# A change to a kernel

A Trainium2 kernel in raw Bass. Each change is traced through the code before it is run; then its result is given, and at the end why.

## The inputs

The reference program's inputs, by name, type and shape:

~~~text
L0_attn_x: float32 [1, 2048, 512]
L0_attn_w_qkv: float32 [1536, 512]
L0_attn_b_qkv: float32 [1536]
L0_attn_w_out: float32 [512, 512]
L0_attn_b_out: float32 [512]
L0_ffn_gate_W_packed: int32 [4096, 256]
L0_ffn_gate_scales: float32 [4096, 16]
L0_ffn_up_W_packed: int32 [4096, 256]
L0_ffn_up_scales: float32 [4096, 16]
L0_ffn_down_W_packed: int32 [512, 2048]
L0_ffn_down_scales: float32 [512, 128]
~~~

## The kernel

This version passes the check below. Parts that the changes do not touch are left out, as marked.

~~~python
from contextlib import ExitStack
import concourse.bass as bass
from concourse import mybir
ALU = mybir.AluOpType
ACT = mybir.ActivationFunctionType
AX = mybir.AxisListType
F32 = mybir.dt.float32
F32R = mybir.dt.float32r
F16 = mybir.dt.float16
BF16 = mybir.dt.bfloat16
I32 = mybir.dt.int32
P = 128
TOKENS = 2048
D = 512
KT = D // P
TB = 512
NTB = TOKENS // TB
# ... lines 18 to 21 left out
NPIECE = 3
GATE, UP, DOWN = 0, 1, 2
FP4_BLOCK = 32
SCALE_ROWS = 8
# ... lines 26 to 33 stand in the diff
GELU_A = 0.044715
GELU_C = 0.7978845608028654
FFN_BACK = CODE * CODE * CODE * 0.25
MASKED = -1e30
def f32(ap):
    return ap.bitcast(F32)
def cols(i, n):
    return slice(i * n, (i + 1) * n)
def split_products(pe, out, w_high, w_low, x_high, x_low, first, last):
    pe.matmul(out, w_high, x_high, start=first, stop=False, skip_group_check=True)
    pe.matmul(out, w_high, x_low, start=False, stop=False, skip_group_check=True)
    return pe.matmul(out, w_low, x_high, start=False, stop=last, skip_group_check=True)
QUARTERS = TB // P
def quarter(j):
    return slice(j * HD, (j + 1) * HD)
class NormConstants:
    def __init__(self, nc, ctx):
        self.averager = ctx.enter_context(nc.sbuf_tensor("averager", [P, HD], F32))
        self.eps = ctx.enter_context(nc.sbuf_tensor("eps", [P, 1], F32))
        self.spreaders = ctx.enter_context(nc.sbuf_tensor("spreaders", [P, QUARTERS, P], F32))
        self.mean = ctx.enter_context(nc.sbuf_tensor("mean", [P, P], F32))
        self.std = ctx.enter_context(nc.sbuf_tensor("std", [P, P], F32))
        self.ready = ctx.enter_context(nc.semaphore("constants_ready"))
    def fill(self, dve):
# ... lines 58 to 61 left out
        for j in range(QUARTERS):
            dve.memset(self.spreaders[j * HD:j * HD + 1, j, :], 1.0).then_inc(self.ready, 1)
    def wait(self, engine):
        engine.wait_ge(self.ready, 3 + QUARTERS)
class Norm:
    def __init__(self, nc, ctx, tag, x, x_high, x_low, centred, squares, constants, mean_bank, var_bank, x_loaded):
        def sem(name):
            return ctx.enter_context(nc.semaphore(f"{tag}_{name}"))
# ... lines 70 to 87 left out
    def quarter_sums(self, pe, bank, tile, k):
        for j in range(QUARTERS):
            last = pe.matmul(bank[quarter(j), 0:P], self.averager[:], tile[:, cols(j, P)],
                             start=(k == 0), stop=(k == KT - 1), skip_group_check=True)
        return last
    def spread(self, pe, bank, quarters):
        for j in range(QUARTERS):
            last = pe.matmul(bank[:, cols(j, P)], self.spreaders[:, j, :], quarters[:], start=True, stop=True,
                             skip_group_check=True)
        return last
    def sums(self, pe, tb):
# ... lines 99 to 102 left out
        for k in range(KT):
            last = self.quarter_sums(pe, self.mean_bank[tb % 2], self.x[:, k, cols(tb, TB)], k)
        last.then_inc(self.sums_ready, 1)
    def take_mean(self, act, tb):
# ... lines 107 to 109 left out
        act.activation(self.mean[:], self.mean_bank[tb % 2][:, 0:P], ACT.Copy).then_inc(self.mean_taken, 1)
    def spread_mean(self, pe, tb):
        pe.wait_ge(self.mean_taken, tb + 1)
        self.spread(pe, self.mean_bank[tb % 2], self.mean).then_inc(self.mean_ready, 1)
# ... lines 114 to 127 left out
    def variance(self, pe, tb):
        if tb >= 2:
            pe.wait_ge(self.normed_ready, KT * (tb - 1))
        for k in range(KT):
            pe.wait_ge(self.squares_ready, KT * tb + k + 1)
            last = self.quarter_sums(pe, self.var_bank[tb % 2], self.squares[:, k, :], k)
        last.then_inc(self.variance_ready, 1)
# ... lines 135 to 140 left out
    def invert(self, dve, tb):
        dve.wait_ge(self.std_ready, tb + 1)
        dve.reciprocal(self.std[:], self.std[:]).then_inc(self.rstd_ready, 1)
    def spread_inverse(self, pe, tb):
        pe.wait_ge(self.rstd_ready, tb + 1)
        self.spread(pe, self.var_bank[tb % 2], self.std).then_inc(self.spread_ready, 1)
    def scale(self, dve, tb):
        dve.wait_ge(self.spread_ready, tb + 1)
        for k in range(KT):
            tile = self.centred[tb % 2][:, k, :]
            dve.tensor_tensor(tile, tile, self.var_bank[tb % 2], ALU.mult).then_inc(self.normed_ready, 1)
# ... lines 152 to 156 left out
    def low(self, pool, tb):
        for k in range(KT):
            pool.wait_ge(self.high_ready, KT * tb + k + 1)
            pool.tensor_tensor(self.x_low[:, k, cols(tb, TB)], self.centred[tb % 2][:, k, :],
                               f32(self.x_high[:, k, cols(tb, TB)]), ALU.subtract).then_inc(self.low_ready, 1)
def ffn(nc, tag, x, bank, constants, packed, scales, x_in, x_out):
    with ExitStack() as ctx:
        def sb(name, shape, dtype):
            return ctx.enter_context(nc.sbuf_tensor(f"{tag}_{name}", shape, dtype))
        def sem(name):
            return ctx.enter_context(nc.semaphore(f"{tag}_{name}"))
# ... lines 168 to 173 left out
        with ExitStack() as overlaid:
            def norm_sb(name, shape):
                return overlaid.enter_context(nc.sbuf_tensor(f"{tag}_{name}", shape, F32))
# ... lines 177 to 209 left out
        block = ctx.enter_context(nc.Block())
        @block.sync
        def _(sp):
# ... lines 213 to 217 left out
            if x_in is not None:
                sp.dma_start(x[:, :, cols(0, TB)], x_in[:, :, cols(0, TB)]).then_inc(x_loaded[0], 16)
            for piece in range(NPIECE):
                load_words(0, piece)
            if x_in is not None:
                for tb in range(1, NTB):
                    sp.dma_start(x[:, :, cols(tb, TB)], x_in[:, :, cols(tb, TB)]).then_inc(x_loaded[tb], 16)
# ... lines 225 to 228 left out
            if x_out is not None:
                for tb in range(NTB):
                    for k in range(KT):
                        st = NTB * (NGROUP - 1) + tb
                        sp.wait_ge(down_free, KT * st + KT + k + 1)
                        sp.dma_start(x_out[:, k, cols(tb, TB)], x[:, k, cols(tb, TB)]).then_inc(stored, 16)
                sp.wait_ge(stored, 16 * NTB * KT)
        @block.tensor
        def _(pe):
            def gate_up_part(gg, s, tb, m, piece, first=False, norm=False):
# ... lines 239 to 243 left out
                for k in range(KT):
# ... lines 245 to 248 left out
                    last = split_products(
# ... lines 250 to 252 left out
                if piece == UP:
                    last.then_inc(gate_up_ready, 1)
# ... lines 255 to 260 left out
            def down(gg, s, tb):
# ... lines 262 to 264 left out
                for k in range(KT):
                    pe.wait_ge(down_free, 32 * gg + (16 * s + 4 * tb + k + 1))
                    for m in range(2):
                        last = split_products(
# ... lines 269 to 271 left out
                    last.then_inc(down_ready, 1)
# ... lines 273 to 321 left out
        def _(dve):
            def unpack(gg, s, piece, first=False):
# ... lines 324 to 342 left out
                dve.tensor_tensor(weight[:, q % 2, :, :], halves,
                                  word_scales[:, piece, :].unsqueeze(1).broadcast_to([P, 2, PIECE]),
                                  ALU.mult).then_inc(weight_ready, 1)
# ... lines 346 to 361 left out
            def add_down(gg, s, tb):
                for k in range(KT):
                    dve.wait_ge(down_ready, 32 * gg + (16 * s + 4 * tb + k + 1))
                    dve.scalar_tensor_tensor(out=x[:, k, cols(tb, TB)], in0=down_bank[k],
                                             scalar=FFN_BACK, in1=x[:, k, cols(tb, TB)],
                                             op0=ALU.mult, op1=ALU.add).then_inc(down_free, 1)
# ... lines 368 to 419 left out
        def _(act):
# ... lines 421 to 425 left out
            def gelu_tiles(gg, s, tb, tiles=range(2), after_down=None):
                for m in tiles:
# ... lines 428 to 436 left out
                    act.activation(inner[:, tb % 2, m, 0, :], product[m], ACT.Copy).then_inc(inner_high_ready, 1)
# ... lines 438 to 484 left out
        def _(pool):
# ... lines 486 to 519 left out
            gelu_tiles(0, 1, 0)
            group(0, 1, False)
            with pool.Fori(1, NGROUP // 2 - 1) as gg:
                group(gg, 0, False)
# ... lines 524 to 556 stand in the diff
         for item in [("chunk", t)] + ([("rows", ROWS_AT[t])] if t in ROWS_AT else [])]
# ... lines 558 to 563 stand in the diff
        return ITEMS_BEFORE.index(item)
    return len(ITEMS_BEFORE) + len(ITEMS) * during + ITEMS.index(item)
def item_at(place):
    if place < len(ITEMS_BEFORE):
# ... lines 568 to 572 left out
class Heads:
    STACK = 3 * HD
    ROWS = STACK + 2
    LOAD = 7 * 16
    def __init__(self, nc, ctx, max_bank, qk_parts, v_parts):
        def sb(name, shape, dtype):
            return ctx.enter_context(nc.sbuf_tensor(name, shape, dtype))
        def sem(name):
            return ctx.enter_context(nc.semaphore(name))
        self.queries, self.keys, self.values = [], [], []
        with ExitStack() as overlaid:
            self.norm_centred = overlaid.enter_context(nc.sbuf_tensor("qkv_centred", [P, 2, KT, TB], F32))
        self.add_slot(nc, ctx)
        self.max_bank, self.qk_parts, self.v_parts = max_bank, qk_parts, v_parts
# ... lines 587 to 592 stand in the diff
        self.key_mask = sb("key_mask", [P, P], F32)
        self.query_mask = sb("query_mask", [P, TB], F32)
        self.masked = sb("masked", [P, 2, TB], F32)
        self.token = sb("token", [P, len(DIAGONAL)], F32)
        self.key_mask_b = sb("key_mask_b", [P, P], BF16)
        with ExitStack() as overlaid:
            self.wv = overlaid.enter_context(nc.sbuf_tensor("wv", [P, KT, D], F32))
# ... lines 600 to 605 stand in the diff
        self.max_scores_ready = sem("max_scores_ready")
        self.max_taken = sem("max_taken")
        self.max_steps = sem("max_steps")
        self.max_parts_ready = sem("max_parts_ready")
        self.rows_in_bank = sem("rows_in_bank")
        self.rows_ready = sem("rows_ready")
    def add_slot(self, nc, ctx):
# ... lines 613 to 622 stand in the diff
                         self.qk_parts[part, bass.ds(h * HD, HD), :]).then_inc(self.loaded[i], 16)
# ... lines 624 to 630 stand in the diff
        if before < 0:
            return
        (kind, j), s = item_at(before)
        if kind == "chunk":
            pe.wait_ge(self.max_taken, 120 * hp + (SLOTS * s + j + 1))
        else:
            pe.wait_ge(self.rows_ready, 12 * hp + (NTB * s + RANK[j] + 1))
    def max_chunk(self, pe, hp, s, m):
# ... lines 639 to 643 left out
        width = TB if c < b else (qt % 4 + 1) * P
        out = self.max_bank[max_bank_of(s, ("chunk", m))]
        last = pe.matmul(out[:, 0:width], self.queries[i][0:self.STACK, cols(qt, P)],
                         self.keys[i][0:self.STACK, c * TB:c * TB + width], start=True, stop=True,
                         skip_group_check=True)
        last.then_inc(self.max_scores_ready, 1)
    def rows(self, pe, hp, s, b, alone=False):
        pe.wait_ge(self.max_parts_ready, 12 * hp + (4 * s + RANK[b] + 1))
        if not alone:
            self.wait_for_max_bank(pe, hp, s, ("rows", b))
        for j in range(4):
            last = pe.matmul(self.max_bank[max_bank_of(s, ("rows", b))][0:2, cols(j, P)],
                             self.max_parts[:, b % 2, j, :], self.ident_r[:],
                             start=True, stop=True, skip_group_check=True)
        last.then_inc(self.rows_in_bank, 1)
    def take_max(self, dve, hp, s, m):
        b, qt, c = CHUNKS[m]
        dve.wait_ge(self.max_scores_ready, 120 * hp + (SLOTS * s + m + 1))
        width = TB if c < b else (qt % 4 + 1) * P
# ... lines 663 to 666 left out
        else:
            d = DIAGONAL.index(m)
            if d >= 2:
                dve.wait_ge(self.max_taken, 120 * hp + (SLOTS * s + DIAGONAL[d - 2] + 1))
            elif s >= 1:
                dve.wait_ge(self.max_taken, 120 * hp + (SLOTS * (s - 1) + DIAGONAL[d - 2] + 1))
# ... lines 673 to 676 left out
    def split_max(self, dve, hp, s, b):
        n = 4 * s + RANK[b]
        dve.wait_ge(self.max_taken, 120 * hp + (SLOTS * s + LAST_CHUNK[b] + 1))
# ... lines 680 to 688 left out
    def store_rows(self, act, hp, s, b):
        act.wait_ge(self.rows_in_bank, 12 * hp + (4 * s + RANK[b] + 1))
        act.activation(self.queries[s % 3][self.STACK:self.ROWS, cols(b, TB)],
                       self.max_bank[max_bank_of(s, ("rows", b))][0:2, :], ACT.Copy).then_inc(self.rows_ready, 1)
FIRST_MAXIMA = 2 * NTB + 7
LEFT_TO_LAST = 3
def head_items_after(ep, s, tb):
    steps = 2 * KT * NTB - FIRST_MAXIMA
# ... lines 697 to 701 left out
def project_in(nc, x, bank, constants, w_v, b_v, w_qk, b_qk, qk_parts, v_parts, heads):
    with ExitStack() as ctx:
        def sb(name, shape, dtype):
            return ctx.enter_context(nc.sbuf_tensor(name, shape, dtype))
        def sem(name):
            return ctx.enter_context(nc.semaphore(name))
        ITEM_BANKS = 4
# ... lines 709 to 736 left out
        block = ctx.enter_context(nc.Block())
        @block.sync
        def _(sp):
# ... lines 740 to 756 left out
            for i in range(ITEM_BANKS):
                sp.wait_ge(stored[i], 16 * (TT + 2 * NTB) // ITEM_BANKS)
# ... lines 759 to 767 left out
            for s in range(ITEM_BANKS):
                sp.wait_ge(stored[s], 16 * (TT + NTILES * NTB) // ITEM_BANKS)
        @block.tensor
        def _(pe):
            def value_items(tts):
                for tt in tts:
# ... lines 774 to 776 left out
                    for k in range(KT):
# ... lines 778 to 783 left out
                        last = pe.matmul(bank[tt % ITEM_BANKS], x_high[:, k, cols(tt, P)], wv_low[:, k, :],
                                         start=False, stop=(k == KT - 1))
                    last.then_inc(item_ready, 1)
# ... lines 787 to 809 left out
            value_items(range(10, TT))
            for ep in range(NTILES // 2):
                for s in range(2):
                    pe.wait_ge(wt_low_ready, 2 * ep + (s + 1))
                    for tb in range(NTB):
                        pe.wait_ge(full_ready, 8 * ep + (TT + 4 * s + tb - ITEM_BANKS + 1))
                        for k in range(KT):
                            last = split_products(pe, bank[tb], wt_high[s][:, k, :], wt_low[s][:, k, :],
                                                  x_high[:, k, cols(tb, TB)], x_low[:, k, cols(tb, TB)],
                                                  k == 0, k == KT - 1)
                        last.then_inc(item_ready, 1)
# ... lines 821 to 827 stand in the diff
        @block.vector
        def _(dve):
            def value_items(tts):
                for tt in tts:
# ... lines 832 to 834 left out
                    dve.tensor_tensor(f32(parts[:, tt % ITEM_BANKS, 0, :]), bank[tt % ITEM_BANKS], v_bias[:],
                                      ALU.add)\
# ... lines 837 to 860 left out
            dve.tensor_copy(heads.ident_r[:], heads.ident[:]).then_inc(heads.constants_ready, 1)
            dve.tensor_copy(heads.ident_b[:], heads.ident[:]).then_inc(heads.constants_ready, 1)
            dve.tensor_copy(heads.key_mask_b[:], heads.key_mask[:]).then_inc(heads.constants_ready, 1)
# ... lines 864 to 879 left out
        def _(act):
            def tile_high(ep, s):
                act.wait_ge(item_ready, 8 * ep + (TT + 4 * (s - 1)))
                act.activation(wt_high[s][:], wt[:, bass.ds(2 * ep + s, 1), :, :].rearrange("p o k c -> p (o k) c"),
                               ACT.Copy).then_inc(wt_high_ready, 1)
            def pair(ep, last_pair):
# ... lines 886 to 900 left out
            act.activation(wv_high[:], wv[:], ACT.Copy).then_inc(wv_high_ready, 1)
# ... lines 902 to 914 left out
            act.activation(wt_high[0][:], wt[:, 0, :, :], ACT.Copy).then_inc(wt_high_ready, 1)
# ... lines 916 to 920 left out
        def _(pool):
# ... lines 922 to 927 left out
            def pair(ep, last_pair):
# ... lines 929 to 953 left out
            with pool.Fori(0, NTILES // 2 - 1) as ep:
                pair(ep, False)
            pair(NTILES // 2 - 1, True)
HPT = P // HD
EARLY_HEADS = range(0, HEADS - HPT)
# ... lines 959 to 977 stand in the diff
            return ctx.enter_context(nc.sbuf_tensor(name, shape, dtype))
        def sem(name):
            return ctx.enter_context(nc.semaphore(name))
        self.wo_high = sb("wo_high", [P, KT, D], F32R)
        with ExitStack() as overlaid:
            self.wo = overlaid.enter_context(nc.sbuf_tensor("wo", [P, KT, D], F32))
        self.wo_low = sb("wo_low", [P, KT, D], F32R)
        self.out_bias = sb("out_bias", [P, KT], F32)
        self.inverse_all = sb("inverse_all", [P, HEADS * TOKENS // P], F32)
        with ExitStack() as overlaid:
            self.from_heads = overlaid.enter_context(nc.sbuf_tensor("from_heads", [P, UNITS, TB], F32))
        self.normed_low = sb("normed_low", [P, UNITS, TB], F32R)
        self.normed_high = sb("normed_high", [P, UNITS, TB], F32R)
        self.inverse = sb("inverse", [P, UNITS, TB], F32)
        self.last_inverse = sb("last_inverse", [P, TB], F32)
# ... lines 993 to 999 left out
        self.unit_loaded = [sem(f"unit_loaded{i}") for i in range(UNITS)]
        self.scaled = sem("scaled")
        self.last_inverse_ready = sem("last_inverse_ready")
# ... lines 1003 to 1010 left out
    def rows(self, n):
        return P - HD if STEPS[n][1] == LATE_K else P
def load_from_heads(queue, o, o_heads, n):
    b, k = STEPS[n]
    queue.dma_start(o.from_heads[0:o.rows(n), n % UNITS, :], o_heads[k * P:k * P + o.rows(n), cols(b, TB)])\
         .then_inc(o.unit_loaded[n % UNITS], 16)
def load_inverse(queue, o, inverses, n):
    b, k = STEPS[n]
    heads = o.rows(n) // HD
    queue.dma_start(o.inverse[0:o.rows(n), n % UNITS, :],
                    inverses[k * HPT:k * HPT + heads, cols(b, TB)].unsqueeze(1).broadcast_to([heads, HD, TB]))\
         .then_inc(o.unit_loaded[n % UNITS], 16)
def move_sums(queue, o, dram, heads, to_chip, moved):
    tile, per_row = o.inverse_tile(heads)
    rows = dram[heads[0]:heads[-1] + 1].rearrange("h t -> (h t)").rearrange("(a t) -> a t", t=per_row)
    queue.dma_start(tile if to_chip else rows, rows if to_chip else tile).then_inc(moved, 16)
def attention(nc, x, bank, o_heads, sums, inverses, w_out, b_out, heads, o):
    with ExitStack() as ctx:
        def sb(name, shape, dtype):
            return ctx.enter_context(nc.sbuf_tensor(name, shape, dtype))
        def sem(name):
            return ctx.enter_context(nc.semaphore(name))
# ... lines 1033 to 1065 stand in the diff
            store(HEADS - 4, 0)
            heads.load(sp, HEADS - 1, 0)
            wait_for_stores(len(EARLY_HEADS))
            move_sums(sp, o, sums, EARLY_HEADS, True, o.sums_loaded)
            for n in range(UNITS):
                load_from_heads(sp, o, o_heads, n)
            store(HEADS - 4, 1)
# ... lines 1073 to 1075 left out
            for n in range(UNITS):
                load_inverse(sp, o, inverses, n)
            store(HEADS - 4, 2)
            wait_for_stores(LAST)
            move_sums(sp, o, sums, LATE_HEADS, True, o.sums_loaded)
# ... lines 1081 to 1083 left out
            for n in range(UNITS, len(STEPS)):
                sp.wait_ge(o.tile_done, KT * (n - UNITS + 1))
                load_from_heads(sp, o, o_heads, n)
                load_inverse(sp, o, inverses, n)
        @block.tensor
        def _(pe):
# ... lines 1090 to 1101 stand in the diff
                width = (b + 1) * TB - q0
                last = pe.matmul(score_bank_of(s, u)[:, 0:width], keys[i][0:ROWS, cols(kt, P)],
                                 queries[i][0:ROWS, q0:q0 + width], start=True, stop=(kt < 4 * b),
                                 skip_group_check=True)
                if kt < 4 * b:
                    last.then_inc(scores_ready, 1)
            def masks(s, u):
# ... lines 1109 to 1130 stand in the diff
                    of, u = divmod(t + AHEAD, SLOTS)
                    scores(hp, s + of, u)
                    masks_of(s + of, u, False)
                    heads.max_chunk(pe, hp, s + 1, t)
                    if t in ROWS_AT:
# ... lines 1136 to 1143 stand in the diff
                first = g == 0 and n == 0 or g > 0 and n == LAST_OF_GROUP[g - 1] + 1
                pe.wait_ge(o.scaled_low, n + 1)
                if n == 0:
                    pe.wait_ge(o.wo_low_ready, 1)
                    pe.wait_ge(heads.max_taken, SLOTS * HEADS)
                    pe.wait_ge(heads.rows_ready, NTB * HEADS)
                for f in range(KT):
                    if first and g >= 1 and g != 6:
                        pe.wait_ge(o.x_updated, KT * (5 if g == 7 else g - 1) + f + 1)
                    split_products(pe, bank[f if g == 6 else 4 + f], o.wo_high[:, k, cols(f, P)],
                                   o.wo_low[:, k, cols(f, P)], o.normed_high[:, n % UNITS, :],
                                   o.normed_low[:, n % UNITS, :], first, n == LAST_OF_GROUP[g])\
                        .then_inc(o.tile_done, 1)
            def last_head(hp):
                for t in range(SLOTS):
                    u = t + AHEAD
                    if u < SLOTS:
                        scores(hp, 0, u)
                        masks_of(0, u, False)
                    if t in ROWS_AT and ROWS_AT[t] in OWN_ROWS:
                        heads.rows(pe, hp, 0, ROWS_AT[t], alone=True)
                    if u < SLOTS:
                        masks_of(0, u, True)
# ... lines 1167 to 1180 stand in the diff
            last_head(HEADS // 3)
        @block.vector
        def _(dve):
            def head(hp, s):
                for m in range(SLOTS):
                    heads.take_max(dve, hp, s + 1, m)
                    if m == LAST_CHUNK[CHUNKS[m][0]]:
                        heads.split_max(dve, hp, s + 1, CHUNKS[m][0])
            heads.fill_ones(dve, 2)
            def scale(n):
# ... lines 1191 to 1207 stand in the diff
                if g == 0:
                    dve.wait_ge(o.bias_loaded, 16)
                for f in range(KT):
                    dve.wait_ge(o.tile_done, KT * n + f + 1)
                    tile = x[:, f, cols(b, TB)]
                    product = bank[f if g == 6 else 4 + f]
                    if k == LATE_K:
                        dve.tensor_tensor(tile, product, tile, ALU.add).then_inc(o.x_updated, 1)
                    else:
                        dve.scalar_tensor_tensor(out=tile, in0=product, scalar=o.out_bias[:, f:f + 1], in1=tile,
                                                 op0=ALU.add, op1=ALU.add).then_inc(o.x_updated, 1)
            def invert(hs, moved):
# ... lines 1220 to 1226 stand in the diff
            head(HEADS // 3 - 1, 1)
            invert(EARLY_HEADS, 1)
            head(HEADS // 3 - 1, 2)
            for n in range(6):
                scale(n)
            invert(LATE_HEADS, 2)
            scale(6)
            scale(7)
# ... lines 1235 to 1246 stand in the diff
            scale(14)
            scale(15)
            update(4)
            last_head_out(1)
            last_head_out(0)
            update(5)
            update(6)
# ... lines 1254 to 1275 stand in the diff
                    exps(hp, s + of, u)
                    if t in ROWS_AT:
                        heads.store_rows(act, hp, s + (ROWS_AT[t] not in OWN_ROWS), ROWS_AT[t])
                    if t % BATCH == BATCH - 1:
                        take_outs(hp, s, t)
            def high(n):
                act.wait_ge(o.scaled, scaled_at(n))
                act.activation(o.normed_high[:, n % UNITS, :], o.from_heads[:, n % UNITS, :], ACT.Copy)\
                   .then_inc(o.scaled_high, 1)
# ... lines 1285 to 1301 stand in the diff
            act.wait_ge(o.wo_loaded, 16)
            act.activation(o.wo_high[:], o.wo[:], ACT.Copy).then_inc(o.wo_high_ready, 1)
# ... lines 1304 to 1312 stand in the diff
                pool.wait_ge(o.scaled_high, n + 1)
                pool.tensor_tensor(o.normed_low[:, n % UNITS, :], o.from_heads[:, n % UNITS, :],
                                   f32(o.normed_high[:, n % UNITS, :]), ALU.subtract).then_inc(o.scaled_low, 1)
def attend(nc, x, bank, constants, w_v, b_v, w_qk, b_qk, w_out, b_out, qk_parts, v_parts, o_heads, sums, inverses):
    with ExitStack() as ctx:
        heads = Heads(nc, ctx, bank[4:8], qk_parts, v_parts)
        project_in(nc, x, bank, constants, w_v, b_v, w_qk, b_qk, qk_parts, v_parts, heads)
        o = OutProjection(nc, ctx)
        attention(nc, x, bank, o_heads, sums, inverses, w_out, b_out, heads, o)
def build(nc, x_in, packed, scales, w_v, b_v, w_qk, b_qk, w_out, b_out, out):
    def scratch(name, shape):
        return nc.dram_tensor(name, shape, F32, kind="Internal").ap()
    qk_parts = scratch("qk_parts", (2, 2 * D, TOKENS))
    v_parts = scratch("v_parts", (HEADS, P, TT, HD))
    o_heads = scratch("o_heads", (D, TOKENS))
    sums = scratch("sums", (HEADS, TOKENS))
    inverses = scratch("inverses", (HEADS, TOKENS))
    with ExitStack() as ctx:
        x = ctx.enter_context(nc.sbuf_tensor("x", [P, KT, TOKENS], F32))
        psum = ctx.enter_context(nc.psum_tensor("psum", [P, 8, TB], F32))
        bank = [psum[:, i, :] for i in range(8)]
        constants = NormConstants(nc, ctx)
        ffn(nc, "ffn1", x, bank, constants, packed, scales, x_in, None)
        attend(nc, x, bank, constants, w_v, b_v, w_qk, b_qk, w_out, b_out, qk_parts, v_parts, o_heads, sums, inverses)
# ... lines 1337 to 1385 left out
~~~

## The check

Each version is built for the chip and then run in the instruction-level simulator with its race detector on. The run must end, and the outputs must be finite and agree with the reference within bounds. A version can fail by a data race, a semaphore race, a deadlock, NaN or inf, wrong values, a read of memory that it has not written, or a refusal by the build. The simulator fills memory that was never written with NaN and refuses most reads of bytes that still belong to an earlier tile.

## Change 1, to the kernel above

~~~diff
--- before.py
+++ after.py
@@ -26,8 +26,6 @@
 HEADS = 16
 HD = D // HEADS
 TT = TOKENS // P
-VCOLS = HD + 1
-LANE = 64
 SM_SCALE = 1.0 / float(HD) ** 0.5
 EPS = 1e-5
 CODE = 2.0 ** 14
@@ -524,33 +522,22 @@
                 group(gg, 1, False)
             group(NGROUP // 2 - 1, 0, False)
             group(NGROUP // 2 - 1, 1, True)
-def tiles_of_block(b):
-    diagonal = [4 * b + 3 - j for j in range(4)]
-    if b < 2:
-        return list(range(4 * b + 4))
-    spread = [kt for j in range(4) for kt in (2 * j, 2 * j + 1, diagonal[j])]
-    return spread + list(range(8, 4 * b))
-LANES = [[(b, kt) for b in lane for kt in tiles_of_block(b)] for lane in ((3, 0), (2, 1))]
-TILES = [tile for pair in zip(*LANES) for tile in pair]
 BLOCKS = (3, 2, 1, 0)
+TILES = [(b, kt) for b in BLOCKS for kt in range(4 * b + 4)]
 RANK = {b: BLOCKS.index(b) for b in BLOCKS}
 CHUNKS = [(b, qt, c) for b in BLOCKS for qt in range(4 * b, 4 * b + 4) for c in range(b + 1)]
 SLOTS = len(TILES)
 FIRST_OF_BLOCK = [[tile[0] for tile in TILES].index(b) for b in BLOCKS]
-LAST_OF_BLOCK = [max(t for t in range(SLOTS) if TILES[t][0] == b) for b in BLOCKS]
 LAST_CHUNK = {b: max(m for m in range(SLOTS) if CHUNKS[m][0] == b) for b in BLOCKS}
-LANE_OF = {b: lane for lane in range(2) for b, _ in LANES[lane]}
-OUTS = [(2,), (3,), (1, 0)]
-OUT_DONE = [max(t for t in range(SLOTS) if TILES[t][0] in blocks) for blocks in OUTS]
-OUTS_BEFORE = {3: 0, 2: 0, 1: 1, 0: 2}
+OUT_DONE = [max(t for t in range(SLOTS) if TILES[t][0] == b) for b in BLOCKS]
+NOUT = len(BLOCKS)
 SCORE_BANKS = 3
 BATCH = 4
 AHEAD = BATCH
-RING = 2 * BATCH
+RING = 3 * BATCH
 DIAGONAL_TILES = [t for t in range(SLOTS) if TILES[t][1] >= 4 * TILES[t][0]]
-ORDER = [t for j in range(0, SLOTS, BATCH)
-         for t in sorted(range(j, j + BATCH), key=lambda t: (t in DIAGONAL_TILES, t not in DIAGONAL_TILES and t % 2, t))]
-FIRST_SCORE = [u for u in range(SLOTS) if TILES[ORDER[u]][0] not in [TILES[t][0] for t in ORDER[:u]]]
+BATCHES = SLOTS // BATCH
+QUADS = [i for i in range(BATCHES) if BATCH * i not in DIAGONAL_TILES]
 ROWS_AT = {3: 0, 19: 3, 31: 2, 39: 1}
 OWN_ROWS = (0,)
 ITEMS = [item for t in range(SLOTS)
@@ -558,6 +545,20 @@
 ITEMS_BEFORE = [item for item in ITEMS if item[0] == "chunk" or item[1] not in OWN_ROWS]
 MAX_BANKS = 4
 DIAGONAL = [m for m in range(SLOTS) if CHUNKS[m][2] == CHUNKS[m][0]]
+def rows_of_values(q):
+    return quarter(QUARTERS - 1 - q)
+def rows_of_sums(q, last_head):
+    return rows_of_values(q) if last_head else quarter(q)
+def diagonal_rounds():
+    for r in range(BATCH + 1):
+        for lane in range(QUARTERS):
+            q = QUARTERS - 1 - lane
+            if r <= q:
+                yield "values", q, r
+            else:
+                yield "sums", lane, r - q - 1
+def out_columns(b):
+    return cols(RANK[b] % 2, 2 * P)
 def place_of(s, item):
     during = s if item[0] == "rows" and item[1] in OWN_ROWS else s - 1
     if during < 0:
@@ -587,6 +588,7 @@
         self.chunk_max = sb("chunk_max", [P, 2, 4, NTB], F32)
         self.minus_max = sb("minus_max", [P, 2, 4], F32)
         self.max_parts = sb("max_parts", [P, 2, 4, 2], F32R)
+        self.ones = sb("ones", [P, HD], F32)
         self.ident = sb("ident", [P, P], F32)
         self.ident_r = sb("ident_r", [P, P], F32R)
         self.ident_b = sb("ident_b", [P, P], BF16)
@@ -600,6 +602,7 @@
             self.wv_high = overlaid.enter_context(nc.sbuf_tensor("wv_high", [P, KT, D], F32R))
             self.wv_low = overlaid.enter_context(nc.sbuf_tensor("wv_low", [P, KT, D], F32R))
         self.add_slot(nc, ctx)
+        self.left_free = sb("left_free", [P, TB], F32)
         self.filled = sem("filled")
         self.constants_ready = sem("heads_constants_ready")
         self.loaded = [sem(f"head_loaded{i}") for i in range(3)]
@@ -613,10 +616,11 @@
         i = len(self.queries)
         self.queries.append(ctx.enter_context(nc.sbuf_tensor(f"queries{i}", [self.ROWS, TOKENS], F32R)))
         self.keys.append(ctx.enter_context(nc.sbuf_tensor(f"keys{i}", [self.ROWS, TOKENS], F32R)))
-        self.values.append(ctx.enter_context(nc.sbuf_tensor(f"values{i}", [P, TT, LANE], F32)))
+        self.values.append(ctx.enter_context(nc.sbuf_tensor(f"values{i}", [P, TT, HD], F32)))
     def fill_ones(self, engine, i):
         engine.memset(f32(self.keys[i][self.STACK:self.ROWS, :]), 1.0).then_inc(self.constants_ready, 1)
-        engine.memset(self.values[i][:, :, HD:LANE], 1.0).then_inc(self.constants_ready, 1)
+        if i == 0:
+            engine.memset(self.ones[:], 1.0).then_inc(self.constants_ready, 1)
     def load(self, sp, h, i):
         for part, row in ((0, 0), (1, HD), (0, 2 * HD)):
             sp.dma_start(f32(self.queries[i][row:row + HD, :]),
@@ -624,7 +628,7 @@
         for part, row in ((0, 0), (0, HD), (1, 2 * HD)):
             sp.dma_start(f32(self.keys[i][row:row + HD, :]),
                          self.qk_parts[part, bass.ds(h * HD + D, HD), :]).then_inc(self.loaded[i], 16)
-        sp.dma_start(self.values[i][:, :, 0:HD],
+        sp.dma_start(self.values[i][:],
                      self.v_parts[bass.ds(h, 1)].rearrange("o p t c -> (o p) t c")).then_inc(self.loaded[i], 16)
     def wait_for_max_bank(self, pe, hp, s, item):
         before = place_of(s, item) - MAX_BANKS
@@ -821,7 +825,7 @@
                         for kind, j in head_items_after(ep, s, tb):
                             if kind == "chunk":
                                 if j == 0:
-                                    pe.wait_ge(heads.constants_ready, 7)
+                                    pe.wait_ge(heads.constants_ready, 6)
                                 heads.max_chunk(pe, 0, 0, j)
                             else:
                                 heads.rows(pe, 0, 0, j)
@@ -959,19 +963,19 @@
 LATE_HEADS = range(HEADS - HPT, HEADS - 1)
 LAST = HEADS - 1
 LATE_K = KT - 1
-STEPS = [(b, k) for b in (2, 3, 1) for k in range(LATE_K)] + [(2, LATE_K), (3, LATE_K)]
+STEPS = [(b, k) for b in (3, 2, 1) for k in range(LATE_K)] + [(3, LATE_K), (2, LATE_K)]
 STEPS += [(0, k) for k in range(LATE_K)] + [(1, LATE_K), (0, LATE_K)]
 STEPS_AT = {1: [0], 2: [1], 3: [2], 4: [3], 5: [4], 6: [5], 7: [6, 7], 8: [8, 9], 9: [10]}
 BEHIND = range(11, len(STEPS))
 UNITS = 8
 LAST_OF_GROUP = [2, 5, 8, 9, 10, 13, 14, 15]
-LAST_HEAD_OUT = (2, 3, 1, 0)
-SCALED = [0, 1, 2, 3, 4, 5, 6, 7, 8, 9, "block 2", 10, 11, 12, "block 3", 13, 14, 15, "block 1", "block 0"]
+LAST_HEAD_OUT = (3, 2, 1, 0)
+SCALED = [0, 1, 2, 3, 4, 5, 6, 7, 8, 9, "block 3", 10, 11, 12, "block 2", 13, 14, 15, "block 1", "block 0"]
 def group_of(n):
     return min(g for g in range(len(LAST_OF_GROUP)) if n <= LAST_OF_GROUP[g])
 def scaled_at(n):
     b, k = STEPS[n]
-    return SCALED.index(f"block {b}" if k == LATE_K else n) + 1
+    return QUARTERS * (SCALED.index(f"block {b}" if k == LATE_K else n) + 1)
 class OutProjection:
     def __init__(self, nc, ctx):
         def sb(name, shape, dtype):
@@ -1033,33 +1037,36 @@
         heads.add_slot(nc, ctx)
         ROWS, queries, keys, values = heads.ROWS, heads.queries, heads.keys, heads.values
         probs = sb("probs", [P, RING, TB], F32)
-        heads_out = sb("heads_out", [P, 2, TB], F32)
-        start = sb("start", [P, 4], F32)
+        heads_out = sb("heads_out", [P, NOUT, 2, P], F32)
+        quads = sb("quads", [P, 2, TB], F32)
+        start = sb("start", [P, 7], F32)
         score_bank, out_bank = bank[0:SCORE_BANKS], bank[SCORE_BANKS]
         scores_ready = sem("scores_ready")
         probs_ready = sem("probs_ready")
         out_ready = sem("out_ready")
         out_free = sem("out_free")
-        out_stored = [sem(f"out_stored{e}") for e in range(len(OUTS))]
+        out_stored = [sem(f"out_stored{e}") for e in range(NOUT)]
+        quad_steps = sem("quad_steps")
+        quads_met = sem("quads_met")
         block = ctx.enter_context(nc.Block())
         @block.sync
         def _(sp):
-            def store(h0, s, outs=range(len(OUTS))):
-                for e in outs:
-                    sp.wait_ge(out_free, 3 * h0 + (3 * s + e + 1 + 3))
-                    for b in OUTS[e]:
-                        row = LANE_OF[b] * LANE
-                        sp.dma_start(o_heads[bass.ds(h0 * HD + s * HD, HD), cols(b, TB)],
-                                     heads_out[row:row + HD, e // 2, :]).then_inc(out_stored[e], 16)
-                        sp.dma_start(sums[bass.ds(h0 + s, 1), cols(b, TB)],
-                                     heads_out[row + HD:row + VCOLS, e // 2, :]).then_inc(out_stored[e], 16)
+            def store(h0, s):
+                for e in range(NOUT):
+                    b = BLOCKS[e]
+                    sp.wait_ge(out_free, NOUT * h0 + (NOUT * s + e + 1 + 2))
+                    for q in range(QUARTERS):
+                        sp.dma_start(o_heads[bass.ds(h0 * HD + s * HD, HD), b * TB + q * P:b * TB + (q + 1) * P],
+                                     heads_out[rows_of_values(q), e, 0, :]).then_inc(out_stored[e], 16)
+                    sp.dma_start(sums[bass.ds(h0 + s, 1), cols(b, TB)].rearrange("o (q t) -> (o q) t", q=QUARTERS),
+                                 heads_out[0:P:HD, e, 1, :]).then_inc(out_stored[e], 16)
             def wait_for_stores(heads_stored):
-                for e in range(len(OUTS)):
-                    sp.wait_ge(out_stored[e], 32 * len(OUTS[e]) * (heads_stored + 1))
+                for e in range(NOUT):
+                    sp.wait_ge(out_stored[e], 80 * (heads_stored + 1))
             heads.load(sp, 2, 2)
             sp.dma_start(o.wo[:], w_out).then_inc(o.wo_loaded, 16)
             sp.dma_start(o.out_bias[:], b_out).then_inc(o.bias_loaded, 16)
-            with sp.Fori(0, HEADS // 3 - 1) as hp:
+            for hp in range(HEADS // 3 - 1):
                 for s in range(3):
                     store(3 * hp, s)
                     heads.load(sp, 3 * hp + (s + 3), s)
@@ -1090,12 +1097,12 @@
             def score_bank_of(s, u):
                 return score_bank[(SLOTS * s + u) % SCORE_BANKS]
             def scores(hp, s, u, first=False):
-                b, kt = TILES[ORDER[u]]
+                b, kt = TILES[u]
                 i = s % 3
-                if u in FIRST_SCORE:
+                if u in FIRST_OF_BLOCK:
                     pe.wait_ge(heads.rows_ready, 12 * hp + (4 * s + RANK[b] + 1))
                     if s == 2 and u == 0:
-                        pe.wait_ge(heads.constants_ready, 9)
+                        pe.wait_ge(heads.constants_ready, 7)
                 if not (first and u < SCORE_BANKS):
                     pe.wait_ge(probs_ready, 120 * hp + (SLOTS * s + u - SCORE_BANKS + 1))
                 q0 = max(b * TB, kt * P)
@@ -1109,22 +1116,49 @@
                 for v in (u - 1, u):
                     pe.matmul(score_bank_of(s, v)[:, 0:P], heads.ident_b[:], heads.key_mask_b[:],
                               start=False, stop=True, skip_group_check=True).then_inc(scores_ready, 1)
-            def with_values(hp, s, t, columns=VCOLS):
+            def value_lane(s, t, q):
                 b, kt = TILES[t]
-                i = s % 3
-                if t in FIRST_OF_BLOCK:
-                    pe.wait_ge(out_free, 9 * hp + (3 * s + OUTS_BEFORE[b] + 3))
-                if t % BATCH == 0:
-                    pe.wait_ge(probs_ready, 120 * hp + (SLOTS * s + t + BATCH))
-                off = max(0, kt * P - b * TB)
-                row = t % 2 * LANE
-                last = pe.matmul(out_bank[row:row + columns, off:TB], values[i][:, kt, 0:columns],
-                                 probs[:, (SLOTS * s + t) % RING, 0:TB - off], start=(t in FIRST_OF_BLOCK),
-                                 stop=(t in LAST_OF_BLOCK), skip_group_check=True)
-                if t in OUT_DONE:
+                col = (q - max(0, kt - 4 * b)) * P
+                return pe.matmul(out_bank[rows_of_values(q), out_columns(b)][:, 0:P], values[s % 3][:, kt, :],
+                                 probs[:, (SLOTS * s + t) % RING, col:col + P], start=(t in FIRST_OF_BLOCK),
+                                 stop=(t in OUT_DONE), skip_group_check=True)
+            def sum_lane(b, tile, q, j, last_head=False):
+                col = (q - j) * P
+                return pe.matmul(out_bank[rows_of_sums(q, last_head), out_columns(b)][:, P:2 * P], heads.ones[:],
+                                 tile[:, col:col + P], start=False, stop=False, skip_group_check=True)
+            def meet_quad(hp, s, i):
+                c = QUADS.index(i)
+                pe.wait_ge(quad_steps, 54 * hp + 18 * (s + 1) + 3 * (c + 1))
+                for q in range(QUARTERS):
+                    last = sum_lane(TILES[BATCH * i][0], quads[:, c % 2, :], q, 0)
+                last.then_inc(quads_met, 1)
+            def meet_batch(hp, s, i, last_head=False):
+                t0 = BATCH * i
+                b = TILES[t0][0]
+                tiles = [probs[:, (SLOTS * s + t0 + j) % RING, :] for j in range(BATCH)]
+                if t0 in FIRST_OF_BLOCK:
+                    pe.wait_ge(out_free, 3 * NOUT * hp + (NOUT * s + RANK[b] + 1))
+                pe.wait_ge(probs_ready, 120 * hp + (SLOTS * s + t0 + BATCH))
+                diagonal = t0 in DIAGONAL_TILES
+                if diagonal and not last_head:
+                    for n, (kind, q, j) in enumerate(diagonal_rounds()):
+                        if n == BATCH * QUARTERS and i - 1 in QUADS:
+                            meet_quad(hp, s, i - 1)
+                        last = value_lane(s, t0 + j, q) if kind == "values" else sum_lane(b, tiles[j], q, j)
+                else:
+                    for j in range(BATCH):
+                        for q in range(j if diagonal else 0, QUARTERS):
+                            last = value_lane(s, t0 + j, q)
+                    if last_head:
+                        for j in range(BATCH):
+                            for q in range(j if diagonal else 0, QUARTERS):
+                                last = sum_lane(b, tiles[j], q, j if diagonal else 0, last_head)
+                if i - 1 in QUADS and not diagonal and not last_head:
+                    meet_quad(hp, s, i - 1)
+                if t0 + BATCH - 1 in OUT_DONE:
                     last.then_inc(out_ready, 1)
             def masks_of(s, u, in_batch):
-                if ORDER[u] in DIAGONAL_TILES and ORDER[u] % 2 == 1 and (u % BATCH == BATCH - 1) == in_batch:
+                if u in DIAGONAL_TILES and u % 2 == 1 and (u % BATCH == BATCH - 1) == in_batch:
                     masks(s, u)
             def head(hp, s):
                 for t in range(SLOTS):
@@ -1136,8 +1170,7 @@
                         heads.rows(pe, hp, s + (ROWS_AT[t] not in OWN_ROWS), ROWS_AT[t])
                     masks_of(s + of, u, True)
                     if t % BATCH == BATCH - 1:
-                        for v in range(t + 1 - BATCH, t + 1):
-                            with_values(hp, s, v)
+                        meet_batch(hp, s, t // BATCH)
             def project(n):
                 k = STEPS[n][1]
                 g = group_of(n)
@@ -1167,14 +1200,11 @@
                     if t % BATCH == BATCH - 1:
                         for n in STEPS_AT.get(t // BATCH, []):
                             project(n)
-                        for v in range(t + 1 - BATCH, t + 1):
-                            with_values(hp, 0, v, columns=LANE)
+                        meet_batch(hp, 0, t // BATCH, last_head=True)
                 for n in BEHIND:
                     project(n)
             for u in range(AHEAD):
                 scores(0, 0, u, first=True)
-                if ORDER[u] in DIAGONAL_TILES and ORDER[u] % 2 == 1:
-                    masks(0, u)
             with pe.Fori(0, HEADS // 3) as hp:
                 for s in range(3):
                     head(hp, s)
@@ -1191,17 +1221,17 @@
                 unit = n % UNITS
                 dve.wait_ge(o.unit_loaded[unit], 32 * (n // UNITS + 1))
                 tile = o.from_heads[0:o.rows(n), unit, :]
-                dve.tensor_tensor(tile, tile, o.inverse[0:o.rows(n), unit, :], ALU.mult).then_inc(o.scaled, 1)
+                dve.tensor_tensor(tile, tile, o.inverse[0:o.rows(n), unit, :], ALU.mult).then_inc(o.scaled, QUARTERS)
             def last_head_out(b):
-                e = [b in blocks for blocks in OUTS].index(True)
+                e = RANK[b]
                 n = STEPS.index((b, LATE_K))
-                row = LANE_OF[b] * LANE
-                dve.wait_ge(out_free, 3 * LAST + e + 1 + 3)
-                dve.reciprocal(o.last_inverse[row:row + HD, :], heads_out[row + HD:row + LANE, e // 2, :])\
-                   .then_inc(o.last_inverse_ready, 1)
+                dve.wait_ge(out_free, NOUT * LAST + e + 1 + 2)
+                dve.reciprocal(o.last_inverse[:, cols(e, P)], heads_out[:, e, 1, :]).then_inc(o.last_inverse_ready, 1)
                 dve.wait_ge(o.last_inverse_ready, LAST_HEAD_OUT.index(b) + 1)
-                dve.tensor_tensor(o.from_heads[P - HD:P, n % UNITS, :], heads_out[row:row + HD, e // 2, :],
-                                  o.last_inverse[row:row + HD, :], ALU.mult).then_inc(o.scaled, 1)
+                for q in range(QUARTERS):
+                    dve.tensor_tensor(o.from_heads[P - HD:P, n % UNITS, cols(q, P)],
+                                      heads_out[rows_of_values(q), e, 0, :],
+                                      o.last_inverse[rows_of_values(q), cols(e, P)], ALU.mult).then_inc(o.scaled, 1)
             def update(g):
                 n = LAST_OF_GROUP[g]
                 b, k = STEPS[n]
@@ -1220,7 +1250,7 @@
                 tile, _ = o.inverse_tile(hs)
                 dve.wait_ge(o.sums_loaded, 16 * moved)
                 dve.reciprocal(tile, tile).then_inc(o.inverse_ready, 1)
-            with dve.Fori(0, HEADS // 3 - 1) as hp:
+            for hp in range(HEADS // 3 - 1):
                 for s in range(3):
                     head(hp, s)
             head(HEADS // 3 - 1, 0)
@@ -1235,12 +1265,12 @@
             update(0)
             scale(8)
             scale(9)
-            last_head_out(2)
+            last_head_out(3)
             update(1)
             scale(10)
             scale(11)
             scale(12)
-            last_head_out(3)
+            last_head_out(2)
             scale(13)
             update(2)
             update(3)
@@ -1254,22 +1284,23 @@
             update(7)
         @block.scalar
         def _(act):
-            def exps(hp, s, u):
-                t = ORDER[u]
-                b, kt = TILES[t]
+            def exps(hp, s, u, summed=True):
+                b, kt = TILES[u]
                 width = TB - max(0, kt * P - b * TB)
+                i = u // BATCH - RING // BATCH
+                if u % BATCH == 0 and summed and i % BATCHES in QUADS:
+                    act.wait_ge(quad_steps, 54 * hp + 18 * (s + i // BATCHES + 1) + 3 * (QUADS.index(i % BATCHES) + 1))
                 act.wait_ge(scores_ready, 120 * hp + (SLOTS * s + u + 1))
-                act.activation(probs[:, (SLOTS * s + t) % RING, 0:width], score_bank[(SLOTS * s + u) % SCORE_BANKS][:, 0:width],
+                act.activation(probs[:, (SLOTS * s + u) % RING, 0:width],
+                               score_bank[(SLOTS * s + u) % SCORE_BANKS][:, 0:width],
                                ACT.Exp, scale=SM_SCALE).then_inc(probs_ready, 1)
-            def take_out(hp, s, e, columns=VCOLS):
-                act.wait_ge(out_ready, 9 * hp + (3 * s + e + 1))
-                act.wait_ge(out_stored[e], 96 * len(OUTS[e]) * hp + 32 * len(OUTS[e]) * (s + 1))
-                rows = slice(min(LANE_OF[b] for b in OUTS[e]) * LANE, max(LANE_OF[b] for b in OUTS[e]) * LANE + columns)
-                act.activation(heads_out[rows, e // 2, :], out_bank[rows, :], ACT.Copy).then_inc(out_free, 1)
-            def take_outs(hp, s, t, columns=VCOLS):
-                for e in range(len(OUTS)):
-                    if t - BATCH < OUT_DONE[e] <= t:
-                        take_out(hp, s, e, columns)
+            def take_out(hp, s, e):
+                act.wait_ge(out_ready, 3 * NOUT * hp + (NOUT * s + e + 1))
+                act.wait_ge(out_stored[e], 240 * hp + 80 * (s + 1))
+                act.activation(heads_out[:, e, :, :], out_bank[:, out_columns(BLOCKS[e])], ACT.Copy).then_inc(out_free, 1)
+            def take_outs(hp, s, t):
+                if t in OUT_DONE:
+                    take_out(hp, s, OUT_DONE.index(t))
             def head(hp, s):
                 for t in range(SLOTS):
                     of, u = divmod(t + AHEAD, SLOTS)
@@ -1285,17 +1316,17 @@
             def last_head(hp):
                 for t in range(SLOTS):
                     if t + AHEAD < SLOTS:
-                        exps(hp, 0, t + AHEAD)
+                        exps(hp, 0, t + AHEAD, summed=False)
                     if t in ROWS_AT and ROWS_AT[t] in OWN_ROWS:
                         heads.store_rows(act, hp, 0, ROWS_AT[t])
                     if t % BATCH == BATCH - 1:
                         for n in STEPS_AT.get(t // BATCH + 1, BEHIND[:3]):
                             high(n)
-                        take_outs(hp, 0, t, columns=LANE)
+                        take_outs(hp, 0, t)
                 for n in BEHIND[3:]:
                     high(n)
             for u in range(AHEAD):
-                exps(0, 0, u)
+                exps(0, 0, u, summed=False)
             with act.Fori(0, HEADS // 3) as hp:
                 for s in range(3):
                     head(hp, s)
@@ -1304,9 +1335,27 @@
             last_head(HEADS // 3)
         @block.gpsimd
         def _(pool):
-            pool.memset(start[:, 0:1], 0.0).then_inc(out_free, 3)
-            for e in range(len(OUTS)):
-                pool.memset(start[:, e + 1:e + 2], 0.0).then_inc(out_stored[e], 32 * len(OUTS[e]))
+            def add_quad(hp, s, i):
+                c = QUADS.index(i)
+                total = quads[:, c % 2, :]
+                steps = 54 * hp + 18 * (s + 1) + 3 * c
+                tiles = [probs[:, (SLOTS * s + BATCH * i + j) % RING, :] for j in range(BATCH)]
+                pool.wait_ge(quads_met, 18 * hp + (6 * s + c + 1))
+                pool.wait_ge(probs_ready, 120 * hp + (SLOTS * s + BATCH * i + 2))
+                pool.tensor_tensor(total, tiles[0], tiles[1], ALU.add).then_inc(quad_steps, 1)
+                for j in (2, 3):
+                    pool.wait_ge(quad_steps, steps + j - 1)
+                    pool.wait_ge(probs_ready, 120 * hp + (SLOTS * s + BATCH * i + j + 1))
+                    pool.tensor_tensor(total, total, tiles[j], ALU.add).then_inc(quad_steps, 1)
+            pool.memset(start[:, 0:1], 0.0).then_inc(out_free, 2)
+            for e in range(NOUT):
+                pool.memset(start[:, e + 1:e + 2], 0.0).then_inc(out_stored[e], 80)
+            pool.memset(start[:, 5:6], 0.0).then_inc(quad_steps, 18)
+            pool.memset(start[:, 6:7], 0.0).then_inc(quads_met, 2)
+            for hp in range(HEADS // 3):
+                for s in range(3):
+                    for i in QUADS:
+                        add_quad(hp, s, i)
             pool.wait_ge(o.wo_high_ready, 1)
             pool.tensor_tensor(o.wo_low[:], o.wo[:], f32(o.wo_high[:]), ALU.subtract).then_inc(o.wo_low_ready, 1)
             for n in range(len(STEPS)):
~~~

### Trace

1. Hunks in order.
- `VCOLS` and `LANE` go.
- `TILES` becomes plain block order: block 3 is t 0..15, block 2 is 16..27, block 1 is 28..35, block 0 is 36..39. `OUT_DONE` = 15, 27, 35, 39, `NOUT` 4, `RING` 12. Diagonal batches are 3, 6, 8, 9, so `QUADS` = [0,1,2,4,5,7].
- New helpers give rows and columns of `out_bank`.
- New SBUF: `ones`, `left_free`; `values` narrows to `HD`; `constants_ready` waits 7→6 and 9→7.
- `STEPS`, `SCALED` and `LAST_HEAD_OUT` swap blocks 2 and 3; `scaled` counts in fours.
- `probs` grows, `heads_out` is [P,4,2,P], `quads` is new; new semaphores `quad_steps`, `quads_met`.
- SP stores five DMAs per block; the SP and DVE `Fori` loops become Python loops.
- PE: `value_lane`, `sum_lane`, `meet_quad`, `meet_batch` replace `with_values`.
- DVE: `last_head_out` works per quarter.
- ACT: `exps` waits on `quad_steps`; `take_out` copies half a bank.
- Pool: `add_quad` and new starting counts.

2. `constants_ready`. Old: slots 0 and 1 give 2 each, three copies give 3, total 7; slot 2 makes 9. New: 2+1+3 = 6, slot 2 makes 7. Both waits equal the full total at that point, and `ones` is inside the 6.

3. `quad_steps` starts at 18, with 18 per head and 54 per `hp`. Head 0, c=0: `steps` = 18; the first add makes 19, j=2 waits 19, j=3 waits 20, the end is 21. `meet_quad` waits 18+3 = 21. Last: hp=4, s=2, c=5 waits 216+54+18 = 288 = 18+15·18. The 16th head takes no quads, and `meet_batch` skips `meet_quad` when `last_head`.

4. `quads_met` starts at 2. `add_quad` for c waits 6s+c+1. Overwriting `quads[:, c % 2, :]` needs the meet of global quad n−2 finished. After meets 0..n−2 the count is 2+(n−1) = n+1, which is the wait. Can it deadlock? Quad n−2 is met one batch after its own and needs only Pool's adds for n−2, so no cycle forms.

5. The `probs` ring against Pool. The exp at batch j overwrites batch j−3. For s=1, u=0: i = −3, i%10 = 7, c=5, wait 18·(1−1+1)+18 = 36, the end of head 0's last quad. For u=40 of s=2 the call is `exps(hp, 3, 0)`: 54hp+54+18, the end of head s=2. `last_head` starts at u=4 with `summed=False`: batch 1 overwrites batch 8 and batch 2 overwrites batch 9 of the earlier head, neither a quad. SLOTS·3 = 120 is a multiple of 12, so slots agree across `hp`.

6. The ring against PE. The exp for batch j waits `scores_ready`. PE issues those scores during batch j−1, after `meet_batch(j−2)`. The Trainium skill, TensorE, states that matmuls complete in program order, so reads of batch j−3 are finished.

7. Accumulation bits. `value_lane` has `start=True` on the first tile of a block, once per quadrant; this clears the bits over the bank on that quadrant. In `diagonal_rounds` round 0 is all values (r=0 ≤ q), so for block 0 every quadrant is cleared before the first `sum_lane`, which then overwrites. Values come 4+3+2+1 = 10; sums for lane L run j = 0..L, also 10. Rows: lane L has q = 3−L, values at `quarter(L)`, sums at `quarter(L)`, and `heads_out[0:P:HD, e, 1, :]` gives query quarter q at partition 32q. The arithmetic agrees.

8. `out_stored[e]`: 5 DMAs give 80, starting at 80. `take_out` waits 80(s+1)+240hp, so the store of the previous head from `heads_out[:, e]` is complete. The store waits `out_free` ≥ 4h+e+3, which is 2 plus take-out number 4h+e+1. Both counts are consistent.

9. `out_bank` is one bank, `bank[3]`; `out_columns` gives columns 0:256 for even rank and 256:512 for odd. `out_free` starts at 2, and after take-out n = 4·head+e it is n+3. `meet_batch` at a block's first batch waits `NOUT * s + RANK[b] + 1` = n+1, which take-out n−2 meets. So PE writes block n while take-out n−1 is not covered by that wait.

10. Does another wait order them? Head 0, e=0: ACT at t=15 issues `exps(u=19)`, which raises `probs_ready` to 20, then `take_out`, reading `out_bank[:, 0:256]` on all 128 partitions after `out_ready` ≥ 1. PE's `meet_batch(i=4)` comes at t=19 and waits `probs_ready` ≥ 20 only, met before the take-out. But earlier PE issues `scores(u=23)` at t=19, which waits `probs_ready` ≥ 23−3+1 = 21. That is `exps(u=20)`, issued by ACT at t=16, behind `take_out` in its queue. So PE's writes to columns 256:512 come after the completion of an ACT instruction issued later than the copy. The Trainium skill, PSUM, gives ScalarE's queue as strict FIFO; it does not state completion order for ScalarE, so this edge rests on issue order. In practice the exp follows the copy through one pipeline. The same columns are reused only at n+2, which the `out_free` wait covers directly.

11. The same edge at other blocks. For e=3: take-out at t=39, then the next head's t=0 issues `exps(u=4)`; PE at t=3 issues `scores(u=7)`, waiting for 5, ahead of `meet_batch(0)`. In `last_head`, for e=2: ACT at t=35 issues `exps(39)`, `high(10)`, then `take_out` of block 1 (columns 0:256). No exp follows. PE at t=36..39 issues no scores; at t=39 it runs `project(10)`, waiting `scaled_low` ≥ 11, which follows `high(10)`, issued before the take-out. Then `meet_batch(9)` waits `out_free` ≥ 60+3+1 = 64, take-out n=61 (e=1), and `probs_ready` for exp 39. Nothing printed orders take-out e=2 against PE's writes to `bank[3]` columns 256:512. The bytes are disjoint, but bank and quadrants are shared. The Trainium skill, PSUM, states that a TensorE write and a ScalarE read on one bank and quadrant collide even at disjoint columns. `project(10)` puts twelve matmuls between, with `x_updated` waits on DVE updates that do not follow this take-out, so the overlap depends on timing while the missing order is structural.

12. DVE operands. In `last_head_out`, both inputs start at `rows_of_values(q)`, the same quadrant; the output starts at partition 96 with 32 partitions. With `last_head` the sums share those rows. `from_heads[96:128]` is fully written over four quarters. `scaled` moves by 4 per item, and `scaled_at` waits for whole items.

13. Order in the tail. `last_head_out(3)` needs take-out e=0 at t=15; `high(9)` comes at t=31 and `high(10)` at t=35, after take-out e=1 at t=27. `high(14)` and `high(15)` come after all take-outs. No cycle shows.

14. Space: `probs` +8 KiB, `quads` +4 KiB, `left_free` +2 KiB, `values` −6 KiB per partition. The total cannot be formed, since allocations are left out.

15. Weighing. Counts, bits and shapes close in steps 2 to 8, 12 and 13. The riskiest new access is ACT's half-bank copy beside PE's writes to the other half. In steady state an indirect edge through `probs_ready` separates them; in the last head at block 1 against block 0 no printed wait does. That bank conflict is possible, not certain on every schedule, and it is the one fault found, so the forecast is a data race on `bank[3]`.

Verdict before the run: it fails with a data race (chance of passing: 42 in 100).

### Result

The version failed with a data race.

~~~text
PsumBankConflict: PSUM bank conflict (core 0): Activation READ(psum) and the earlier PE WRITE(psum) both use PSUM bank 3, partitions 0-31, and nothing orders them: the earlier instruction is PE instruction #10684 and engine Activation is only synchronized with PE instructions through #10668.
Prior Instruction I-8538 :  PE Matmult out=[dt.float32@psum_set+1792:[[4096, 32], [1, 128]]] in=[dt.float32@probs_set+384:[[6144, 128], [1, 128]], dt.float32@values0_set:[[512, 128], [1, 32]]] start_tensor_calc=True stop_tensor_calc=False tile_size=(128, 32) tile_position=(0, 0) 
Current Instruction I-11621 : ACT Activation wait:S[out_stored2]>=1280 out=[dt.float32@heads_out_set+512:[[1024, 128], [1, 256]]] in=[dt.float32@psum_set+1536:[[4096, 128], [1, 256]], 0, 1, 0] func=ActivationFunctionType.Copy  update:S[out_free]++1
~~~

## Trying a fix

Step 11 found this fault. `out_stored2` >= 1280 is 240·5+80, so I-11621 is the last head's block 1 `take_out`. I-8538, at psum+1792, is block 0's first value matmul in bank 3's other half. `meet_batch(9)` must wait for take-out 62, making `out_free` 65.

~~~diff
--- before.py
+++ after.py
@@ -1138,5 +1138,5 @@
                 tiles = [probs[:, (SLOTS * s + t0 + j) % RING, :] for j in range(BATCH)]
                 if t0 in FIRST_OF_BLOCK:
-                    pe.wait_ge(out_free, 3 * NOUT * hp + (NOUT * s + RANK[b] + 1))
+                    pe.wait_ge(out_free, 3 * NOUT * hp + (NOUT * s + RANK[b] + (2 if last_head else 1)))
                 pe.wait_ge(probs_ready, 120 * hp + (SLOTS * s + t0 + BATCH))
                 diagonal = t0 in DIAGONAL_TILES
~~~

Each block of the last head now starts after the preceding block's copy; block 0 waits for 60+3+2 = 65, which take-out 62 supplies. That copy follows `high(10)`, and PE reaches the wait after `project(10)`, so no new cycle appears. Earlier heads keep their edge through `probs_ready`. Space and increments do not change. The remaining risk is a fault in the tail that this one hid. Chance of passing: 85 in 100.

The patched version passed the check.

The passing run confirms that the added order removes the reported conflict and that 65 brings no deadlock; the patched version was not run on a chip. I-8538 is not the first value matmul that block 0 issues: its `probs_set+384` is q = 3, so it is the fourth, and the first on partitions 0-31. It follows the twelve matmuls of `project(10)` and the three for q = 0, 1 and 2. The patch cures the fault. The only overlap that it removes is the faulty one, between block 1's copy and block 0's matmuls in the last head. For blocks 3, 2 and 1 there, the stronger wait makes direct an order that `probs_ready` already carried. Earlier heads still lean on that chain.

## Why change 1 failed

The rule that decides the case is the one cited in step 11, from the Trainium skill, PSUM: order is owed per bank and quadrant, and disjoint columns do not lift it. Before the change the two lanes lay in different quadrants, and a block in a lane waited on `out_free` for the take-out of the block before it in that lane.

A chip is exposed too: where the accesses overlap, the skill page gives status 1004 and wrong reads. That was not run.

The trace in hindsight. Step 11 decided it, and step 9 supplied the arithmetic.

The result settles step 15's "possible, not certain on every schedule" for the checker: it reports the missing order itself. The indirect `probs_ready` edge of step 10 drew no report in heads 0 to 14, in the failing version or in the patched version, which settles nothing about the chip. Step 14's open space sum rested on left-out allocations; the build accepted it. Steps 2 and 13 leaned partly on left-out lines.

To carry over. When a change double-buffers within one PSUM bank by columns and loosens the free-slot semaphore by one, check that every copy out is ordered against PE's next write by bank and quadrant. Check the final iteration separately, because an incidental wait chain that protects the steady state may end there.
